# A change to a kernel

A Trainium2 kernel in raw Bass. Each change is traced through the code before it is run; then its result is given, and at the end why.

## The inputs

The reference program's inputs, by name, type and shape:

~~~text
x: float32 [2, 128, 512]
ctx_1024: float32 [2, 2048, 512]
mask_BxS2_bk0: bool [2, 2048]
L0_xattn_g1: float32 [512]
L0_xattn_b1: float32 [512]
L0_xattn_g2: float32 [512]
L0_xattn_b2: float32 [512]
L0_xattn_Wq: float32 [512, 1024]
L0_xattn_Wkv: float32 [512, 2048]
L0_xattn_Wout: float32 [1024, 512]
L0_attn_qw: float32 [512, 512]
L0_attn_kw: float32 [512, 512]
L0_attn_vw: float32 [512, 512]
L0_attn_ow: float32 [512, 512]
L0_ffn_Wg: float32 [512, 2048]
L0_ffn_bg: float32 [2048]
L0_ffn_Wu: float32 [512, 2048]
L0_ffn_bu: float32 [2048]
L0_ffn_Wd: float32 [2048, 512]
L0_ffn_bd: float32 [512]
L0_ffn_Wq: float32 [512, 512]
L0_ffn_keys: float32 [4, 64, 2, 64]
L0_ffn_down_embed: float32 [2048, 512]
L0_ffn_up_embed: float32 [2048, 512]
~~~

## The kernel

This version passes the check below. Parts that the changes do not touch are left out, as marked.

~~~python
from contextlib import ExitStack
import numpy as np
import concourse.bass as bass
from concourse import mybir
F32 = mybir.dt.float32
F32R = mybir.dt.float32r
U8 = mybir.dt.uint8
U32 = mybir.dt.uint32
ALU = mybir.AluOpType
ACT = mybir.ActivationFunctionType
AX = mybir.AxisListType
P = 128
EPS = 1e-5
HI, LO = 0, 1
def perceiver_layer(nc, x, ctx1024, mask, g1, b1, g2, b2, Wq, Wkv, Wout, qw, kw, vw, ow,
                    Wg, bg, Wu, bu, Wd, bd, fWq, keys, down, up, rope_cos, rope_sin, causal, select, out):
    B, L, D = x.shape
    N = ctx1024.shape[1]
    KD = D // P
    INNER = Wq.shape[1]
    DH = 64
    H = INNER // DH
# ... lines 23 to 25 left out
    HG = 4
    G = H // HG
    STEPS = B * H
    UNITS = B * G
# ... lines 30 to 40 left out
    with ExitStack() as stack:
        def sb(name, shape, dt=F32):
            return stack.enter_context(nc.sbuf_tensor(name, shape, dt))
        def sem(name):
            return stack.enter_context(nc.semaphore(name))
        W = sb("W", [P, 16384], F32R)
        with nc.sbuf_tensor("QA", [P, 8192], F32R) as QA:
            pass
        with nc.sbuf_tensor("OTA", [P, 4096], F32R) as OTA:
            pass
        tail = sb("tail", [P, 4096])
        late = sb("late", [P, 4096])
        with nc.sbuf_tensor("XS", [P, 4096], F32) as XS:
            pass
        XA = sb("XA", [P, 8192], F32R)
        KV = sb("KV", [P, 8192], F32R)
        raw = sb("raw", [P, 2048])
        work = sb("work", [P, 2048])
        xst = sb("xst", [P, CW])
        with nc.sbuf_tensor("xres", [P, B, D], F32) as xres:
            pass
        with nc.sbuf_tensor("QL", [P, 2048], F32R) as QL:
            pass
        PT = sb("PT", [P, 2, 2, CW], F32R)
        KLO = sb("KLO", [P, 2, 2, CW], F32R)
        O = sb("O", [P, B, INNER])
        ident = sb("ident", [P, P])
        vrow = sb("vrow", [48, P])
        vec = sb("vec", [P, 48])
        hbg = sb("hbg", [P, 16])
        mraw = sb("mraw", [P, CW], U8)
        st = sb("st", [P, 4, 6])
        mv = sb("mv", [P, 4, 2])
        rstd = sb("rstd", [P, 4])
        half = sb("half", [P, 4])
        mold = sb("mold", [P, B, H])
        mcur = sb("mcur", [P, 2, HG])
        negm = sb("negm", [P, 2, HG])
        dm = sb("dm", [P, 2, HG])
        alpha = sb("alpha", [P, 2, HG])
        rs = sb("rs", [P, 2, HG])
        lsum = sb("lsum", [P, B, H])
        small = sb("small", [P, 64])
        pS = stack.enter_context(nc.psum_tensor("pS", [P, 2, 512], F32))
        pJ = stack.enter_context(nc.psum_tensor("pJ", [P, 2, 512], F32))
        pT = stack.enter_context(nc.psum_tensor("pT", [P, 2, 512], F32))
        pV = stack.enter_context(nc.psum_tensor("pV", [P, 512], F32))
        pX = stack.enter_context(nc.psum_tensor("pX", [P, 512], F32))
        WKV = W[:, :].rearrange("p (s k n) -> p s k n", s=2, k=KD)
        WQ = KV[:, :].rearrange("p (s k n) -> p s k n", s=2, k=KD)
        QT = QA[:, :].rearrange("p (s h t) -> p s h t", s=2, h=H)
        QZ, QHL = 0, 1
        XT = XA[:, :].rearrange("p (c s k n) -> p c s k n", c=2, s=2, k=KD)
        KHH = KV[:, 0:4096].rearrange("p (c j h n) -> p c j h n", c=2, j=2, h=2)
        QLv = QL[:, :].rearrange("p (m t) -> p m t", m=H // 2)
        ROWS = (slice(0, DH), slice(DH, P))
        VT = KV[:, 4096:8192].rearrange("p (c s t n) -> p c s t n", c=2, s=2, t=NT)
        SP = work[:, 0:1024].rearrange("p (c n) -> p c n", c=2)
        MB = work[:, 1024:2048].rearrange("p (c n) -> p c n", c=2)
        pVh = pV[:, :].rearrange("p (h s e) -> p h s e", h=HG, s=2)
        rawc = raw[:, :].rearrange("p (t d) -> p t d", t=NT)
        Of = O[:, :, :].rearrange("p b n -> p (b n)")
        Kg1, Kb1, Kg2, Kb2, Kbg, Kbu = 0, 4, 8, 12, 16, 32
        d_x = sem("d_x"); d_vec = sem("d_vec"); d_wq = sem("d_wq"); d_wkv = [sem(f"d_wkv{k}") for k in range(4)]
# ... lines 105 to 111 stand in the diff
        s_qk = sem("s_qk"); s_ttr = sem("s_ttr"); s_negm = sem("s_negm"); s_exp = sem("s_exp")
        s_proj = sem("s_proj"); s_kvh = sem("s_kvh"); s_kvl = sem("s_kvl")
        s_tr = sem("s_tr"); s_pth = sem("s_pth"); s_ptl = sem("s_ptl"); s_pv = sem("s_pv")
        s_dmt = sem("s_dmt"); s_dm = sem("s_dm"); s_alpha = sem("s_alpha"); s_lt = sem("s_lt"); s_osc = sem("s_osc"); s_ohalf = sem("s_ohalf"); s_oadd = sem("s_oadd")
        d_w = [sem(f"d_w{i}") for i in range(4)]; d_key = sem("d_key"); d_rope = sem("d_rope"); d_sel = sem("d_sel"); d_out = sem("d_out"); d_bd = sem("d_bd"); d_down = [sem("d_down0"), sem("d_down1")]; s_eh = sem("s_eh"); s_el = sem("s_el")
        s_whi = sem("s_whi"); s_wlo = sem("s_wlo"); s_wuse = sem("s_wuse")
        s_src = sem("s_src")
        s_tt = sem("s_tt"); s_th = sem("s_th"); s_tl = sem("s_tl")
        s_dve = sem("s_dve"); s_ln = sem("s_ln"); s_pn = sem("s_pn")
        s_y = sem("s_y"); s_qkv = sem("s_qkv"); s_mx = sem("s_mx"); s_pn2 = sem("s_pn2"); s_ath = sem("s_ath"); s_atl = sem("s_atl")
        s_vh = sem("s_vh"); s_vl = sem("s_vl"); s_rope = sem("s_rope"); s_kz = sem("s_kz")
        s_sc = sem("s_sc"); s_sm = sem("s_sm"); s_se = sem("s_se"); s_pt2 = sem("s_pt2"); s_p2h = sem("s_p2h"); s_p2l = sem("s_p2l"); s_pv2 = sem("s_pv2")
        s_kt = sem("s_kt"); s_kh = sem("s_kh"); s_kl = sem("s_kl"); s_q2 = sem("s_q2"); s_q2h = sem("s_q2h"); s_q2l = sem("s_q2l"); s_sim = sem("s_sim")
        s_gu = sem("s_gu"); s_ge = sem("s_ge"); s_gur = sem("s_gur"); s_a = sem("s_a"); s_ah = sem("s_ah"); s_al = sem("s_al"); s_mo = sem("s_mo")
        s_dve2 = sem("s_dve2"); s_tk = sem("s_tk"); s_tke = sem("s_tke"); s_gn = sem("s_gn"); s_pl = sem("s_pl"); s_simc = sem("s_simc"); s_gt = sem("s_gt"); s_gh = sem("s_gh"); s_gl = sem("s_gl")
        s_selr = sem("s_selr"); s_iota = sem("s_iota")
        s_gd = sem("s_gd"); s_gexp = sem("s_gexp"); s_md = sem("s_md"); s_hs = sem("s_hs"); s_hs1 = sem("s_hs1"); s_dt = sem("s_dt"); s_dh = sem("s_dh"); s_dl = sem("s_dl")
        s_w = sem("s_w"); s_we = sem("s_we"); s_wr = sem("s_wr"); s_c = sem("s_c"); s_chi = sem("s_chi"); s_cl = sem("s_cl"); s_eo = sem("s_eo")
        s_ex = sem("s_ex"); s_exe = sem("s_exe"); s_fin = sem("s_fin")
        w4 = lambda w: w.rearrange("(k p) n -> p k n", p=P)
        blocks = [w4(Wout)[:, 0:4, :], w4(Wout)[:, 4:8, :], w4(qw), w4(kw), w4(vw), w4(ow), w4(fWq)]
        for f in range(4):
            blocks += [w4(Wg)[:, :, 512 * f:512 * f + 512], w4(Wu)[:, :, 512 * f:512 * f + 512],
                       w4(Wd)[:, 4 * f:4 * f + 4, :]]
        for f in range(4):
            blocks += [w4(down)[:, 4 * f:4 * f + 4, :], w4(up)[:, 4 * f:4 * f + 4, :]]
        NB = len(blocks)
        FB = 7
        EB = FB + 12
        is_down = lambda n: n >= EB and (n - EB) % 2 == 0
        n_split = lambda n: sum(not is_down(m) for m in range(n))
        stage_of = lambda n: 0 if n < 2 else n if n < 4 else 1 - n % 2
        users = lambda n: [m for m in range(n) if stage_of(m) == stage_of(n)]
        staged = lambda n: (raw[:, :], work[:, :], late[:, 0:2048], late[:, 2048:4096])[stage_of(n)]
        slot_of = lambda n: 5 if n == 0 else (n - 1) % 4 if n < FB else (2, 3, 0, 4, 1)[(n - FB) % 5]
        slot = lambda n, part: (XA[:, 4096:8192] if slot_of(n) == 4 else XA[:, 0:4096] if slot_of(n) == 5 else W[:, 4096 * slot_of(n):4096 * slot_of(n) + 4096])[
            :, 2048 * part:2048 * part + 2048]
        def wait_used(eng, n):
            kind, q = ((n - FB) % 3, (n - FB) // 3) if n < EB else ((n - EB) % 2, (n - EB) // 2)
            if n < 6:
                eng.wait_ge(s_wuse, n + 1)
            elif n == 6:
                eng.wait_ge(s_q2, 2)
            elif n < EB:
                eng.wait_ge(s_mo if kind == 2 else s_gu, 4 * q + 4)
            else:
                eng.wait_ge(s_eo if kind == 1 else s_w, 4 * q + 4)
        def slot_free(eng, n):
            before = [m for m in range(n) if slot_of(m) == slot_of(n)]
            if before or slot_of(n) == 4:
                wait_used(eng, before[-1] if before else 5)
            elif n > 0:
                eng.wait_ge(s_proj, LAT + STEPS * ROUNDS)
            else:
                eng.wait_ge(s_proj, LAT + STEPS * ROUNDS - STEPS // 2)
        slot4 = lambda n, part: slot(n, part).rearrange("p (k n) -> p k n", k=4)
        def wait_staged(eng, n):
            eng.wait_ge(d_w[stage_of(n)], 16 * (len(users(n)) + 1))
        OT = OTA[:, :].rearrange("p (s c t) -> p s c t", s=2, c=8)
        HT = XA[:, 0:2048].rearrange("p (s c t) -> p s c t", s=2, c=4)
        QTs = XA[:, 2048:4096].rearrange("p (s c t) -> p s c t", s=2, c=4)
        AT = XA[:, 4096:6144].rearrange("p (s c t) -> p s c t", s=2, c=4)
        VV = Of[:, 1024:2048].rearrange("p (b n) -> p b n", b=B)
        PV2 = tail[:, 0:1024].rearrange("p (c n) -> p c n", c=2)
# ... lines 176 to 186 left out
        s_passed = sem("s_passed")
# ... lines 188 to 221 left out
        def unit_of(u, first):
            return (u % B, u // B, u // B % 2) if first else (u // G, u % G, u % 2)
        LAT = G * HG
        def part_at(it, t, first, last):
            u, i = t // HG, t % HG
            if first and u < UNITS - 2:
                g, slot_ = u // B + 1, 2 * (u % B) + i // 2
                return (HG * g + slot_, slot_, g % 2, g, 1, True, HG * B * (g - 1)) if i % 2 else None
# ... lines 230 to 232 left out
            return (HG * (U + 1) + i - (STEPS - LAT), i, (u + 1) % 2, (u + 1) % G, (u + 1) // G % 2, False, HG * U)
# ... lines 234 to 239 left out
        def kv_copy(i, par, lat, s, op):
            src = pJ[:, i % 2, 0:T2 if lat else CW]
            if i < 2:
                for h, r in enumerate(ROWS):
# ... lines 244 to 252 left out
        def _(sp):
# ... lines 254 to 259 left out
            for k in range(KD):
# ... lines 261 to 301 left out
                    sp.wait_ge(s_tr, STEPS * (ROUNDS + 1))
                if n == 5:
                    sp.wait_ge(s_pv, STEPS * (ROUNDS + 1))
                    sp.dma_start(xres[:, :, :], x_v).then_inc(d_x, 16)
                if is_down(n):
                    q = (n - EB) // 2
                    for j in range(2):
                        if q == 0 and j == 0:
                            sp.wait_ge(s_wlo, n_split(users(n)[-1]) + 1)
                        elif q > 0:
                            sp.wait_ge(s_dt, 4 * q - 2 + 2 * j)
                        sp.dma_start(raw[:, 1024 * j:1024 * j + 1024].rearrange("p (k n) -> p k n", k=2),
                                     blocks[n][:, 2 * j:2 * j + 2, :]).then_inc(d_down[j], 16)
                    continue
                if n > EB + 3:
                    sp.wait_ge(s_el, n - EB - 3)
                elif users(n):
                    sp.wait_ge(s_wlo, n_split(users(n)[-1]) + 1)
                sp.dma_start(staged(n).rearrange("p (k n) -> p k n", k=4), blocks[n]).then_inc(d_w[stage_of(n)], 16)
            sp.wait_ge(s_fin, 1)
            sp.dma_start(out.rearrange("b p d -> p b d"), an).then_inc(d_out, 16)
            sp.wait_ge(d_out, 16)
        @block.gpsimd
        def _(pool):
            gp = nc.gpsimd
            gp.memset(half[:, :], -0.5).then_inc(s_zero, 1)
            gp.memset(ident[:, :], 0.0).then_inc(s_ident, 1)
            pool.wait_ge(s_ident, 1)
            gp.affine_select(out=ident[:, :], in_=ident[:, :], compare_op=ALU.not_equal, fill=1.0,
                             base=0, pattern=[[-1, P]], channel_multiplier=1).then_inc(s_ident, 1)
            gp.memset(QA[:, 0:4096].bitcast(U32), 0).then_inc(s_zero, 1)
            def rsqrt(n, ready, count, done):
                pool.wait_ge(ready, count)
                gp.tensor_scalar(rstd[:, 0:n], mv[:, 0:n, 1], EPS, None, ALU.add).then_inc(s_rst, 1)
                rs_count[0] += 1
                pool.wait_ge(s_rst, rs_count[0])
                gp.tensor_tensor(rstd[:, 0:n], rstd[:, 0:n], half[:, 0:n], ALU.pow).then_inc(done, 1)
            def split_lo(n):
                pool.wait_ge(s_whi, n_split(n) + 1)
                gp.tensor_tensor(slot(n, LO), staged(n), slot(n, HI).bitcast(F32), ALU.subtract).then_inc(s_wlo, 1)
            rs_count = [0]
            pool.wait_ge(s_zero, 1)
            rsqrt(2, s_stat, 1, s_lat)
            rsqrt(2, s_stat, 2, s_lat)
            def block_lo(e, k, c, n):
                pool.wait_ge(s_xh, e + 1)
                gp.tensor_tensor(XT[:, c, LO, k, 0:n], xst[:, 0:n], XT[:, c, HI, k, 0:n].bitcast(F32), ALU.subtract).then_inc(s_xT, 1)
            gp.memset(work[:, 1024:2048], 0.0).then_inc(s_zero, 1)
            for k in range(KD):
                pool.wait_ge(s_xh, k + 1)
                gp.tensor_tensor(XT[:, 1, LO, k, 0:T2], xst[:, T2 * (k % 2):T2 * (k % 2) + T2], XT[:, 1, HI, k, 0:T2].bitcast(F32),
                                 ALU.subtract).then_inc(s_xT, 1)
            for k in (0, 2, 3):
                pool.wait_ge(s_wkvh, k + 1)
                gp.tensor_tensor(WKV[:, LO, k, :], wkv_stage(k), WKV[:, HI, k, :].bitcast(F32), ALU.subtract).then_inc(s_wkvl, 1)
            def beside(q, i, par, g, c, lat, used):
                if i < 2:
                    w = T2 if lat else CW
                    pool.wait_ge(s_kvh, q + 1)
                    passed(pool)
                    for h in range(2):
                        pool.dma_start(KHH[ROWS[1 - h], par, i, h, 0:w], KHH[ROWS[h], par, i, h, 0:w]).then_inc(d_kd, 16)
            for j in range(2):
                pool.wait_ge(s_ql, 4 * j + 4)
# ... lines 366 to 374 stand in the diff
                gp.tensor_scalar(rstd[:, :], mv[:, :, 1], EPS, None, ALU.add).then_inc(s_rst, 1)
                pool.wait_ge(s_rst, r + 3)
                gp.tensor_tensor(rstd[:, :], rstd[:, :], half[:, :], ALU.pow).then_inc(s_lat, 1)
            def unit(it, u, first):
                b, g, _ = unit_of(u, first)
                par = u % 2
                U = UNITS * it + u
                hs = slice(HG * g, HG * g + HG)
                pool.wait_ge(s_negm, HG * U + HG)
                if not first:
                    gp.tensor_tensor(dm[:, par, :], mold[:, b, hs], mcur[:, par, :], ALU.subtract).then_inc(s_dmt, 1)
                    pool.wait_ge(s_dmt, U - UNITS + 1)
                passed(pool)
                gp.tensor_copy(mold[:, b, hs], mcur[:, par, :]).then_inc(s_dm, 1)
                pool.wait_ge(s_exp, HG * U + HG)
                if first:
                    gp.tensor_copy(lsum[:, b, hs], rs[:, par, :]).then_inc(s_osc, 1)
                else:
                    pool.wait_ge(s_alpha, U - UNITS + 1)
                    gp.tensor_tensor(lsum[:, b, hs], lsum[:, b, hs], alpha[:, par, :], ALU.mult).then_inc(s_lt, 1)
                    ov = O[:, b, 256 * g:256 * g + 256].rearrange("p (h e) -> p h e", h=HG)
                    gp.tensor_tensor(ov, ov, alpha[:, par, :].unsqueeze(2).broadcast_to([P, HG, DH]), ALU.mult)
                    pool.wait_ge(s_lt, U - UNITS + 1)
                    gp.tensor_tensor(lsum[:, b, hs], lsum[:, b, hs], rs[:, par, :], ALU.add).then_inc(s_osc, 1)
            def round_(it, first, last):
                for u in range(UNITS):
                    c = u // G
                    prep = (c == 0 and not first) or (c == 1 and not last)
                    r = 2 * it - 1 + c
                    for i in range(HG):
# ... lines 405 to 412 stand in the diff
                    unit(it, u, first)
                    if last and u == G:
                        split_lo(0)
            round_(0, True, False)
            with pool.Fori(1, ROUNDS) as it:
                round_(it, False, False)
            round_(ROUNDS, False, True)
            def row_rstd(i, b):
                pool.wait_ge(s_ln, 2 * i + b + 1)
                gp.tensor_scalar(rstd[:, b:b + 1], mv[:, b:b + 1, 1], EPS, None, ALU.add).then_inc(s_rst, 1)
                pool.wait_ge(s_rst, 2 + 2 * ROUNDS + 2 * i + b + 1)
                gp.tensor_tensor(rstd[:, b:b + 1], rstd[:, b:b + 1], half[:, b:b + 1], ALU.pow).then_inc(s_pn, 1)
            for n in range(1, 4):
                split_lo(n)
            for b in range(B):
                row_rstd(0, b)
            for n in range(4, FB + 2):
                split_lo(n)
            for b in range(B):
                row_rstd(1, b)
            pool.wait_ge(s_pv2, 8)
            gp.memset(KV[:, 0:1024].bitcast(U32), 0).then_inc(s_kz, 1)
            gp.iota(IOTA, [[1, NK]], base=0, channel_multiplier=0, allow_small_or_imprecise_dtypes=True)
            gp.iota(W8, [[-1, 8]], base=8, channel_multiplier=0, allow_small_or_imprecise_dtypes=True)
            gp.memset(delta[:, :], 0.0).then_inc(s_iota, 1)
            pool.wait_ge(s_iota, 1)
            gp.memset(delta[:, P - 1:P], 1.0).then_inc(s_iota, 1)
            split_lo(FB + 2)
            for ft in range(16):
                for n in tile_splits(ft):
                    split_lo(n)
            for e in range(ETS):
                pool.wait_ge(s_md, e + 1)
                gp.tensor_tensor(MW[:, 0:512], MW[:, 0:512], MW[:, 512:1024], ALU.add).then_inc(s_hs1, 1)
                pool.wait_ge(s_hs1, e + 1)
                if e >= 2:
                    pool.wait_ge(s_c, e - 1)
                gp.tensor_tensor(HS[:, e % 2, :], MW[:, 0:256], MW[:, 256:512], ALU.add).then_inc(s_hs, 1)
        @block.scalar
        def _(act):
            ac = nc.scalar
            act.wait_ge(s_vt, 1)
            ac.activation(vec[:, :], pX[:, 0:48], ACT.Copy).then_inc(s_vec, 1)
            act.wait_ge(s_vec, 1)
            ac.mul(hbg[:, :], vec[:, Kbg:Kbg + 16], 0.5)
            act.wait_ge(d_wq, 32)
            ac.activation(WQ[:, HI, 0:2, :], raw[:, :].rearrange("p (k n) -> p k n", k=2), ACT.Copy).then_inc(s_wqh, 1)
            ac.activation(WQ[:, HI, 2:4, :], O[:, :, :], ACT.Copy).then_inc(s_wqh, 1)
            def wkv_hi(k):
                act.wait_ge(d_wkv[k], 16)
                ac.activation(WKV[:, HI, k, :], wkv_stage(k), ACT.Copy).then_inc(s_wkvh, 1)
            def x_evac(e, k, c, kg, kb):
                act.wait_ge(s_xtr, e + 1)
                act.wait_ge(s_xT, e)
                for dst in (xst[:, :], XT[:, c, HI, k, :]):
                    last = ac.activation(dst, pX[:, :], ACT.Identity, bias=vec[:, kb:kb + 1], scale=vec[:, kg:kg + 1])
                last.then_inc(s_xh, 1)
            def split_hi(n, quarter=None):
                if not quarter:
                    wait_staged(act, n)
                    slot_free(act, n)
                cs = slice(0, 2048) if quarter is None else slice(512 * quarter, 512 * quarter + 512)
                ins = ac.activation(slot(n, HI)[:, cs], staged(n)[:, cs], ACT.Copy)
                if quarter in (None, 3):
                    ins.then_inc(s_whi, 1)
            for k in range(KD):
                act.wait_ge(s_xtr, k + 1)
                if k >= 2:
                    act.wait_ge(s_xT, k - 1)
                for dst in (xst[:, T2 * (k % 2):T2 * (k % 2) + T2], XT[:, 1, HI, k, 0:T2]):
                    last = ac.activation(dst, pL[k % 2][:, 0:T2], ACT.Identity, bias=vec[:, Kb2 + k:Kb2 + k + 1],
                                         scale=vec[:, Kg2 + k:Kg2 + k + 1])
                last.then_inc(s_xh, 1)
            wkv_hi(0)
            for m in range(H // 2):
                act.wait_ge(s_q, m + 1)
                if m == 0:
                    act.wait_ge(s_zero, 3)
                ac.activation(QT[0:DH, QZ, 2 * m, :], pJ[0:DH, m % 2, 0:T2], ACT.Copy)
                ac.activation(QT[DH:P, QZ, 2 * m + 1, :], pJ[DH:P, m % 2, 0:T2], ACT.Copy).then_inc(s_qh, 1)
                if m < 3:
                    wkv_hi(m + 1)
            def kv_hi(q, i, par, g, c, lat, used):
                act.wait_ge(s_proj, q + 1)
                if not (type(used) is int and used == 0):
                    act.wait_ge(s_qk if i < 2 else s_pv, used)
                kv_copy(i, par, lat, HI, lambda dst, src, hi: ac.activation(dst, src, ACT.Copy)).then_inc(s_kvh, 1)
            for i in range(HG):
                kv_hi(i, i, 0, 0, 1, True, 0)
            def round_(it, first, last):
                w = P if first else CW
                def pt_hi(t):
                    T = STEPS * it + t
# ... lines 506 to 511 stand in the diff
                        U = UNITS * it + u
                        act.wait_ge(s_dm, U + 1)
                        ac.activation(alpha[:, u % 2, :], dm[:, u % 2, :], ACT.Exp, scale=XSC).then_inc(s_alpha, 1)
                for t in range(STEPS):
                    u, i, c = t // HG, t % HG, t // (STEPS // 2)
                    par = u % 2
                    T = STEPS * it + t
                    act.wait_ge(s_negm, T + 1)
                    if i == 0 and not (first and u < 2):
                        act.wait_ge(s_osc, UNITS * it + u - 1)
                    ac.activation(SP[:, t % 2, 0:w], SP[:, t % 2, 0:w], ACT.Exp, bias=negm[:, par, i:i + 1],
                                  scale=XSC, accum_out=rs[:, par, i:i + 1]).then_inc(s_exp, 1)
                    part = part_at(it, t, first, last)
                    if part:
                        kv_hi(*part)
                    if i == 0 and u > 0:
                        rescale(u - 1)
                    if t > 0:
                        pt_hi(t - 1)
                    k = t % (STEPS // 2) - 7
                    if 0 <= k < KD and ((c == 0 and not first) or (c == 1 and not last)):
                        x_evac(4 + 4 * (2 * it - 1 + c) + k, k, 1 - c, Kg1 + k, Kb1 + k)
                    if last and STEPS // 2 <= t < STEPS // 2 + 4:
                        split_hi(0, t - STEPS // 2)
                    if last and t >= STEPS - 4 + 1:
                        split_hi(1, t - STEPS + 3)
                rescale(UNITS - 1)
                pt_hi(STEPS - 1)
            round_(0, True, False)
            with act.Fori(1, ROUNDS) as it:
                round_(it, False, False)
            round_(ROUNDS, False, True)
            split_hi(1, 3)
            split_hi(2)
            nb = [0]
            def transposed_hi(dst, b, c0=0):
                act.wait_ge(s_tt, nb[0] + 1)
                ac.activation(dst[:, HI, c0:c0 + 4, L * b:L * b + L], pT[:, nb[0] % 2, :].rearrange("p (c t) -> p c t", c=4),
                              ACT.Copy).then_inc(s_th, 1)
                nb[0] += 1
            for b in range(B):
                transposed_hi(OT, b)
                transposed_hi(OT, b, 4)
            split_hi(3)
            split_hi(4)
            def values_hi(b):
                if b == 0:
                    act.wait_ge(s_qkv, 3)
                else:
                    act.wait_ge(s_wuse, 5)
                ac.activation(VV[:, b, :], (pV, pX)[b][:, :], ACT.Copy).then_inc(s_vh, 1)
            def keys_hi(b):
                act.wait_ge(s_tt, nb[0] + 1)
                if b == 0:
                    act.wait_ge(s_kz, 1)
                for h in range(4):
                    rows = slice(SD * h, SD * h + SD)
                    last = ac.activation(KB[rows, HI, :, b, h, :], pT[rows, nb[0] % 2, :].rearrange("p (c t) -> p c t", c=4), ACT.Copy)
                last.then_inc(s_th, 1)
                nb[0] += 1
            transposed_hi(HT, 0)
            transposed_hi(HT, 1)
            split_hi(5)
            values_hi(0)
# ... lines 576 to 651 left out
                    ac.activation(ZS, ZS, ACT.Ln).then_inc(s_tke, 1)
                if j == 3:
                    act.wait_ge(s_tk, 3 * b + 3)
                    ac.activation(EXC, EXC, ACT.Exp).then_inc(s_tke, 1)
            def front(e):
                n = EB + 2 * (e // 4)
                act.wait_ge(s_dt, e + 1)
                if e % 4 == 0:
                    slot_free(act, n)
                ac.activation(slot(n, HI)[:, 512 * (e % 4):512 * (e % 4) + 512], pS[:, 0, :], ACT.Copy).then_inc(s_dh, 1)
                act.wait_ge(s_gd, e + 1)
                if e >= 1:
                    act.wait_ge(s_md, e)
                ac.activation(EW, pJ[:, :, :].rearrange("p a n -> p (a n)"), ACT.Exp).then_inc(s_gexp, 1)
            front(0)
            for e in range(ETS):
                if e + 1 < ETS:
                    front(e + 1)
                if e % 4 >= 2 and e < ETS - 4:
                    n, j = EB + 2 * (e // 4) + 3, e % 4 - 2
                    if j == 0:
                        wait_staged(act, n)
                        slot_free(act, n)
                    cs = slice(1024 * j, 1024 * j + 1024)
                    ac.activation(slot(n, HI)[:, cs], staged(n)[:, cs], ACT.Copy).then_inc(s_eh, 1)
                act.wait_ge(s_w, e + 1)
                if e >= 1:
                    act.wait_ge(s_c, e)
                ac.activation(WE, pS[:, 1, 0:T2], ACT.Tanh, scale=0.5).then_inc(s_we, 1)
                act.wait_ge(s_c, e + 1)
                if e >= 2:
                    act.wait_ge(s_eo, e - 1)
                ac.activation(GT[:, e % 2, HI, :], WC[:, e % 2, :], ACT.Copy).then_inc(s_chi, 1)
        @block.vector
        def _(dve):
            ve = nc.vector
            links = [0]
            def link(ins):
                links[0] += 1
                ins.then_inc(s_ch, 1)
                dve.wait_ge(s_ch, links[0])
            def low(dst, src, hi):
                return ve.tensor_tensor(dst, src, hi.bitcast(F32), ALU.subtract)
            dve.wait_ge(d_x, 16)
            for i, src in enumerate((xres, SP)):
                for b in range(B):
                    last = ve.bn_stats(st[:, b, :], src[:, b, :])
                link(last)
                for b in range(B):
                    last = ve.bn_aggr(mv[:, b, :], st[:, b, :])
                last.then_inc(s_stat, 1)
                dve.wait_ge(s_lat, i + 1)
                dve.wait_ge(s_stat, i + 1)
                for b in range(B):
                    last = ve.tensor_scalar(SP[:, b, :], src[:, b, :], mv[:, b, 0:1], rstd[:, b:b + 1], ALU.subtract, ALU.mult)
                if i == 0:
                    link(last)
                else:
                    last.then_inc(s_latn, 1)
            for j in range(2):
                dve.wait_ge(s_wqh, j + 1)
                src = (raw[:, :].rearrange("p (k n) -> p k n", k=2), O[:, :, :])[j]
                low(WQ[:, LO, 2 * j:2 * j + 2, :], src, WQ[:, HI, 2 * j:2 * j + 2, :]).then_inc(s_wql, 1)
            for m in range(H // 2):
# ... lines 716 to 721 stand in the diff
            def kv_lo(q, i, par, g, c, lat, used):
                dve.wait_ge(s_kvh, q + 1)
                kv_copy(i, par, lat, LO, low).then_inc(s_kvl, 1)
            for i in range(HG):
                kv_lo(i, i, 0, 0, 1, True, 0)
            def round_(it, first, last):
                w = P if first else CW
                def pt_lo(t):
                    dve.wait_ge(s_pth, STEPS * it + t + 1)
                    low(PT[:, t % 2, LO, 0:w], pT[:, t % 2, 0:w], PT[:, t % 2, HI, 0:w]).then_inc(s_ptl, 1)
                def add_output(u):
                    U = UNITS * it + u
                    b, g, _ = unit_of(u, first)
                    o = O[:, b, 256 * g:256 * g + 256].rearrange("p (h e) -> p h e", h=HG)
                    dve.wait_ge(s_pv, HG * U + HG)
                    dve.wait_ge(s_osc, U + 1)
                    if first:
                        ve.tensor_copy(o, pVh[:, :, HI, :]).then_inc(s_ohalf, 1)
                    else:
                        ve.tensor_tensor(o, pVh[:, :, HI, :], o, ALU.add).then_inc(s_ohalf, 1)
                    dve.wait_ge(s_ohalf, U + 1)
                    ve.tensor_tensor(o, pVh[:, :, LO, :], o, ALU.add).then_inc(s_oadd, 1)
                for t in range(STEPS):
                    u, i, c = t // HG, t % HG, t // (STEPS // 2)
                    b, g, _ = unit_of(u, first)
                    par = u % 2
                    T = STEPS * it + t
                    prep = (c == 0 and not first) or (c == 1 and not last)
                    r = 2 * it - 1 + c
                    dve.wait_ge(s_qk, T + 1)
                    if not (first and t < 2):
                        dve.wait_ge(s_tr, T - 1)
                    if i == 0 and not (first and u < 2):
                        dve.wait_ge(s_dm, UNITS * it + u - 1)
                    if t % 16 == 0 and not first:
                        dve.wait_ge(s_mb, 2 * it - 1 + c)
                    passed(dve)
                    ve.tensor_tensor_reduce(out=SP[:, t % 2, 0:w], in0=pS[:, t % 2, 0:w], in1=MB[:, c, 0:w], scale=1.0,
                                            scalar=-3e38 if first else mold[:, b, HG * g + i:HG * g + i + 1],
                                            op0=ALU.add, op1=ALU.max, accum_out=mcur[:, par, i:i + 1]).then_inc(s_ttr, 1)
                    dve.wait_ge(s_ttr, T + 1)
                    ve.tensor_scalar(negm[:, par, i:i + 1], mcur[:, par, i:i + 1], -XSC, None, ALU.mult).then_inc(s_negm, 1)
                    if i == 1 and u > 0:
                        add_output(u - 1)
                    part = part_at(it, t, first, last)
                    if part:
                        kv_lo(*part)
                    if t > 0:
                        pt_lo(t - 1)
                    if prep and t % 16 < NT:
                        if t % 16 == 0:
                            dve.wait_ge(d_raw, 16 * r + 16)
                        ve.bn_stats(st[:, t % 16, :], rawc[:, t % 16, :]).then_inc(s_bn, 1)
                        if t % 16 == NT - 1:
                            dve.wait_ge(s_bn, NT * r + NT)
                            passed(dve)
                            for k in range(NT):
                                ins = ve.bn_aggr(mv[:, k, :], st[:, k, :])
                            ins.then_inc(s_stat, 1)
                    if prep and t % 16 in (4, 5):
                        if t % 16 == 4:
                            dve.wait_ge(s_stat, r + 3)
                            dve.wait_ge(s_lat, r + 3)
                            passed(dve)
# ... lines 786 to 790 left out
                    if prep and t % 16 == 6:
# ... lines 792 to 1043 left out
        def _(pe):
# ... lines 1045 to 1054 left out
            for k in range(KD):
# ... lines 1056 to 1060 left out
            pe.wait_ge(s_xT, KD)
            pe.wait_ge(s_wql, 2)
            for m in range(H // 2):
                if m >= 2:
                    pe.wait_ge(s_ql, m - 1)
                for k in range(KD):
                    last = product(pJ[:, m % 2, 0:T2], lambda s: WQ[:, s, k, P * m:P * m + P],
                                   lambda s: XT[:, 1, s, k, 0:T2], k == 0, k == KD - 1)
                last.then_inc(s_q, 1)
            def project(q, i, par, g, c, lat, used):
                if not (type(q) is int and q < 2):
                    pe.wait_ge(s_kvl, q - 1)
                if i < 2:
                    w = T2 if lat else CW
                    for k in range(KD):
                        last = product(pJ[:, i % 2, 0:w], lambda s: WKV[:, s, k, P * (2 * g + i):P * (2 * g + i + 1)],
                                       lambda s: XT[:, c, s, k, 0:w], k == 0, k == KD - 1)
                else:
                    for n, t in enumerate([i - 2] if lat else [2 * i - 4, 2 * i - 3]):
                        for k in range(KD):
                            last = product(pJ[:, i % 2, 256 * n:256 * n + 256],
                                           lambda s: XT[:, c, s, k, P * t:P * t + P],
                                           lambda s: WKV[:, s, k, INNER + 256 * g:INNER + 256 * g + 256], k == 0, k == KD - 1)
                last.then_inc(s_proj, 1)
            pe.wait_ge(s_ql, H // 2)
            pe.wait_ge(s_wkvl, KD - 1)
            pe.wait_ge(s_wkvl1, 1)
            for i in range(HG):
                project(i, i, 0, 0, 1, True, 0)
            def round_(it, first, last_round):
                w = P if first else CW
                tiles = w // P
                def transpose_p(t):
                    T = STEPS * it + t
                    pe.wait_ge(s_exp, T + 1)
                    if not (first and t < 2):
                        pe.wait_ge(s_ptl, T - 1)
                    for n in range(tiles):
                        last = te.transpose(pT[:, t % 2, P * n:P * n + P], SP[:, t % 2, P * n:P * n + P], ident[:, :])
                    last.then_inc(s_tr, 1)
                def values(t):
                    u, i = t // HG, t % HG
                    T = STEPS * it + t
                    U = UNITS * it + u
                    pe.wait_ge(s_ptl, T + 1)
                    b, g, par = unit_of(u, first)
                    if i == 0:
                        pe.wait_ge(s_kvl, HG * g + HG if first else HG * U + HG - (STEPS - LAT))
                        if not (first and u == 0):
                            pe.wait_ge(s_oadd, U)
                    for n in range(tiles):
                        for s in (HI, LO):
                            last = te.matmul(pVh[:, i, :, :], PT[:, t % 2, s, P * n:P * n + P],
                                             VT[:, par, :, b if first else n, DH * i:DH * i + DH],
                                             start=n == 0 and s == HI, stop=n == tiles - 1 and s == LO)
                    last.then_inc(s_pv, 1)
                for t in range(STEPS):
                    u, i, c = t // HG, t % HG, t // (STEPS // 2)
                    b, g, par = unit_of(u, first)
                    T = STEPS * it + t
                    if i % 2 == 0:
                        pe.wait_ge(s_kvl, HG * g + i // 2 + 1 if first else T + i // 2 - i + 1 - (STEPS - LAT))
                    if not (first and t < 2):
                        pe.wait_ge(s_ttr, T - 1)
# ... lines 1125 to 1131 stand in the diff
                    te.matmul(pS[:, t % 2, 0:w], QT[:, QZ, h, cols], KLO[:, par, i // 2, n], start=False, stop=True).then_inc(s_qk, 1)
                    part = part_at(it, t, first, last_round)
                    if part:
                        if i == 0 and u == G - 1 and not first:
                            pe.wait_ge(s_xT, 8 * it + 4)
                        if i == 0 and u == UNITS - 1:
                            pe.wait_ge(s_xT, 8 * it + 8)
                        project(*part)
                    k = t % (STEPS // 2) - 7
                    if 0 <= k < KD and ((c == 0 and not first) or (c == 1 and not last_round)):
                        r = 2 * it - 1 + c
                        if k == 0:
                            pe.wait_ge(s_norm, r + 1)
                        pe.wait_ge(s_xh, 4 + 4 * r + k)
                        for n in range(NT):
                            last = te.transpose(pX[:, P * n:P * n + P], rawc[:, n, P * k:P * k + P], ident[:, :])
                        last.then_inc(s_xtr, 1)
                    if t >= 1:
                        transpose_p(t - 1)
                    if t >= 2:
                        values(t - 2)
                transpose_p(STEPS - 1)
                values(STEPS - 2)
                values(STEPS - 1)
            round_(0, True, False)
            with pe.Fori(1, ROUNDS) as it:
                round_(it, False, False)
            round_(ROUNDS, False, True)
            pe.wait_ge(s_ptl, STEPS * (ROUNDS + 1))
            pe.wait_ge(s_oadd, UNITS * (ROUNDS + 1))
            nb = [0]
            def transpose_rows(src, b, ready, count, c0=0):
                pe.wait_ge(ready, count)
                if nb[0] >= 2:
                    pe.wait_ge(s_tl, nb[0] - 1)
                for c in range(4):
                    last = te.transpose(pT[:, nb[0] % 2, P * c:P * c + P], src[:, b, P * (c0 + c):P * (c0 + c) + P], ident[:, :])
                last.then_inc(s_tt, 1)
                nb[0] += 1
            def weight_ready(n):
                if n > EB + 1:
                    pe.wait_ge(s_el, n - EB - 1)
                else:
                    pe.wait_ge(s_wlo, n_split(n) + 1)
            def rows(dst, src, b, n, k0=0, start=True, stop=True):
                for k in range(4):
                    last = product(dst, lambda s: src[:, s, k0 + k, L * b:L * b + L], lambda s: slot4(n, s)[:, k, :],
                                   start and k == 0, stop and k == 3)
                return last
            for b in range(B):
                transpose_rows(O, b, s_src, b + 1)
                transpose_rows(O, b, s_src, b + 1, 4)
            for b in range(B):
                pe.wait_ge(s_tl, 2 * b + 2)
                for n in range(2):
                    weight_ready(n)
                    last = rows(pS[:, b, :], OT, b, n, 4 * n, n == 0, n == 1)
                    if b == 1:
                        last.then_inc(s_wuse, 1)
                    elif n == 1:
                        last.then_inc(s_y, 1)
            def project_rows(m, b):
                weight_ready(2 + m)
                rows((pS[:, b, :], pJ[:, b, :], (pV, pX)[b][:, :])[m], HT, b, 2 + m).then_inc(s_wuse if b == 1 else s_qkv, 1)
# ... lines 1196 to 1388 left out
~~~

## The check

Each version is built for the chip and then run in the instruction-level simulator with its race detector on. The run must end, and the outputs must be finite and agree with the reference within bounds. A version can fail by a data race, a semaphore race, a deadlock, NaN or inf, wrong values, a read of memory that it has not written, or a refusal by the build. The simulator fills memory that was never written with NaN and refuses most reads of bytes that still belong to an earlier tile. The race detector takes semaphore waits and drains, with what follows from them, as order. Queue order serves between TensorE's matmuls and transposes, except in the row-tile case below; on another engine it does not order a compute instruction's write after an earlier compute instruction's read, whatever the distance. It also counts as data races, when nothing orders them, two engines on one PSUM bank and 32-partition quadrant, reads included; two matmuls from different row tiles of one tiling mode into one bank and quadrant; and two Pool instructions in which different Q7 cores both read or both write the same 16 partitions, the cores being counted from each operand's start partition. A wait on an engine's compute instruction covers its earlier compute instructions. Most reads of SBUF or PSUM bytes last written under another tensor's name are refused, padding included.

## Change 1, to the kernel above

~~~diff
--- before.py
+++ after.py
@@ -105,7 +105,7 @@
         d_raw = sem("d_raw"); d_kd = sem("d_kd"); d_q = [sem("d_q0"), sem("d_q1")]; d_mask = sem("d_mask")
         s_ident = sem("s_ident"); s_zero = sem("s_zero"); s_vt = sem("s_vt"); s_vec = sem("s_vec")
         s_wqh = sem("s_wqh"); s_wql = sem("s_wql"); s_wkvh = sem("s_wkvh"); s_wkvl = sem("s_wkvl"); s_wkvl1 = sem("s_wkvl1")
-        s_q = sem("s_q"); s_qh = sem("s_qh"); s_ql = sem("s_ql")
+        s_q = sem("s_q"); s_qh = sem("s_qh"); s_qhl = sem("s_qhl"); s_ql = sem("s_ql")
         s_stat = sem("s_stat"); s_rst = sem("s_rst"); s_lat = sem("s_lat"); s_latn = sem("s_latn"); s_bn = sem("s_bn"); s_ch = sem("s_chain")
         s_norm = sem("s_norm"); s_xtr = sem("s_xtr"); s_xh = sem("s_xh"); s_xT = sem("s_xT")
         s_mb = sem("s_mb")
@@ -366,9 +366,9 @@
                 heads = QT.rearrange("p s (m h) t -> p s m h t", h=2)[:, :, 4 * j:4 * j + 4]
                 for h in range(2):
                     pool.dma_start(heads[ROWS[1 - h], QHL, :, h, :], QLv[ROWS[h], 4 * j:4 * j + 4, :]).then_inc(d_q[j], 16)
-                    pool.dma_start(heads[ROWS[h], QHL, :, h, :], heads[ROWS[h], QZ, :, h, :]).then_inc(d_q[j], 16)
-            for i in range(2):
-                beside(i, i, 0, 0, 1, True, 0)
+                if j == 0:
+                    for i in range(2):
+                        beside(i, i, 0, 0, 1, True, 0)
             def chunk_rstd(r):
                 pool.wait_ge(s_stat, r + 3)
                 passed(pool)
@@ -405,8 +405,8 @@
                         part = part_at(it, HG * u + i, first, last)
                         if part:
                             beside(*part)
-                    if prep and u % G in (1, 2):
-                        for k in ((0,), (1, 2, 3))[u % G - 1]:
+                        k = HG * (u % G) + i - 7
+                        if prep and 0 <= k < KD:
                             block_lo(4 + 4 * r + k, k, 1 - c, CW)
                     if prep and u % G == 0:
                         chunk_rstd(r)
@@ -506,6 +506,8 @@
                     act.wait_ge(s_tr, T + 1)
                     if not (first and t < 2):
                         act.wait_ge(s_pv, T - 1)
+                    else:
+                        act.wait_ge(d_q[t], 32)
                     ac.activation(PT[:, t % 2, HI, 0:w], pT[:, t % 2, 0:w], ACT.Copy).then_inc(s_pth, 1)
                 def rescale(u):
                     if not first:
@@ -716,6 +718,9 @@
                 dve.wait_ge(s_qh, m + 1)
                 low(QLv[0:DH, m, :], pJ[0:DH, m % 2, 0:T2], QT[0:DH, QZ, 2 * m, :])
                 low(QLv[DH:P, m, :], pJ[DH:P, m % 2, 0:T2], QT[DH:P, QZ, 2 * m + 1, :]).then_inc(s_ql, 1)
+                for h in range(2):
+                    last = ve.tensor_copy(QT[ROWS[h], QHL, 2 * m + h, :], QT[ROWS[h], QZ, 2 * m + h, :].bitcast(F32))
+                last.then_inc(s_qhl, 1)
                 if m == 1:
                     dve.wait_ge(s_wkvh, 2)
                     low(WKV[:, LO, 1, :], wkv_stage(1), WKV[:, HI, 1, :]).then_inc(s_wkvl1, 1)
@@ -1125,7 +1130,8 @@
                     if i == 0:
                         pe.wait_ge(d_kd, 64 * (g + 1) if first else 64 * (UNITS * it + u - (UNITS - G) + 1))
                         if first and t % (STEPS // 2) == 0:
-                            pe.wait_ge(d_q[c], 64)
+                            pe.wait_ge(d_q[c], 32)
+                            pe.wait_ge(s_qhl, 4 * c + 4)
                     h, cols = HG * g + i, slice(L * b, L * b + L)
                     n = cols if first else slice(0, CW)
                     te.matmul(pS[:, t % 2, 0:w], QT[:, QHL, h, cols], KHH[:, par, i // 2, i % 2, n], start=True, stop=False)
~~~

### Trace

1. Hunks in order.
 - Semaphores: `s_qhl` is added.
 - Pool prologue: the two QZ-to-QHL DMAs per `j` go, so `d_q[j]` ends at 32 instead of 64. The two `beside` calls move between `j=0` and `j=1`.
 - Pool round: `block_lo` moves into the `i` loop with `k = HG * (u % G) + i - 7`.
 - ACT `pt_hi`: in round 0, `t` of 0 and 1 wait `d_q[t]` for 32.
 - DVE query loop: two `tensor_copy` per `m` write QHL and increment `s_qhl`.
 - PE: the wait becomes `d_q[c]` 32 plus `s_qhl` `4 * c + 4`.

2. Sizes. `O` is [P, B, INNER] and `Of[:, 1024:2048]` splits by B=2, which fits INNER=1024, so H=16, G=4, STEPS=32, UNITS=8. T2=256 and CW=512. One extra semaphore and no extra memory.

3. Are the new copies legal and complete? For m=3, h=1 the copy reads `QT[64:128, QZ, 7, :]` as F32 and writes `QT[64:128, QHL, 7, :]` as F32R. Both are SBUF on the same partitions, and the element size is 4 bytes. The source was written by the ACT copy that increments `s_qh`, and the DVE has waited `s_qh` at m+1. The increment sits on the h=1 copy, and a wait on it covers the h=0 copy. The removed DMA moved `heads[ROWS[h], QZ, :, h, :]` to the same place, so the bytes are the same.

4. Do the copies collide with the remaining DMAs into QHL? The DMA writes `heads[ROWS[1 - h], QHL, :, h, :]`: for even heads partitions 64-127, for odd heads 0-63. The copy writes the opposite half of each head. The two are disjoint.

5. Does PE see complete QHL data? In round 0, `unit_of` gives g=u//2. Steps 0-15 use heads 0-7, which are m=0..3, needing `s_qhl` 4 and `d_q[0]`. Steps 16-31 use heads 8-15, needing `s_qhl` 8 and `d_q[1]`. The waits stand at t=0 and t=16, where i=0 and `t % 16 == 0`. Two DMAs give 16 each, so 32 is the full count; the Trainium skill's DMA page says only the full count shows that data landed, and 32 is the total of both. Closed by count.

6. Does the inserted DVE work disturb `pJ`? At m=2 PE waits `s_ql` 1, which is on the second `low` of m=0, the last DVE reader of that bank. The copies after it touch only SBUF. The ACT read of the bank precedes `s_qh`, hence the DVE read. No bank conflict arises.

7. QHL is now written at m=0 instead of after `s_ql` 4. Could earlier content of QA[:, 4096:8192], which occupies the place of `late`, still be in use? The obvious candidate is `wkv_stage(k)`, whose definition is left out. In the passing code the Pool DMAs into QHL followed Pool reads of stages 0, 2 and 3 with no wait on `s_wkvl`, and nothing before `s_ql` 4 waits for those reads, so those stages in QHL would already race. Stage 1 is different: its DVE read at m=1 precedes `s_ql` 4, so the old code would have protected it there, while the new m=0 copy of heads 0 and 1 would not. Nothing printed places stage 1 there; this remains an unseen residue, and the printed lines show no earlier user.

8. QL and PT. `QL` is released at the place where `PT` (2048 words) is allocated. Then `PT[:, 0, HI, 0:128]` covers QL words 0-127 (m=0), `PT[:, 0, LO]` starts at 512 (m=2), `PT[:, 1, HI]` at 1024 (m=4) and `PT[:, 1, LO]` at 1536 (m=6). The `j=0` DMAs read m=0..3 and the `j=1` DMAs m=4..7. Does `pt_hi(1)` overwrite QL while the later `j=1` DMA reads it? `act.wait_ge(d_q[t], 32)` with t=1 waits exactly that pair, and t=0 waits the first. DVE `pt_lo` follows `s_pth`, so it inherits the order. Later PT writes follow in ACT and PE chains. Both slots are protected by the right member.

9. Deadlock from moving `beside` before the `j=1` DMAs? `beside(0)` and `beside(1)` wait `s_kvh` 1 and 2. These need ACT `kv_hi` after `s_proj` 1 and 2, which need PE past `s_ql` 8, `s_wkvl` 3 and `s_wkvl1` 1. DVE raises `s_ql` with no wait on Pool's `d_q`; Pool raised the `s_wkvl` counts before this loop. `project` with q<2 has no `s_kvl` wait. So Pool passes, then finds `s_ql` 8 met and issues `j=1`. ACT's wait in `pt_hi(1)` comes after its own `kv_hi` calls. No cycle. The body of `passed` is left out, but its order of calls on Pool is unchanged.

10. KHH lies over WQ HI. The early `beside` DMAs write after `s_kvh`, itself after projections that PE issued behind all WQ matmuls. PE in-order completion, as the TensorE page of the Trainium skill states, makes `s_proj` cover those reads.

11. `block_lo` mapping. With u%4=1, i=3 gives k=0; u%4=2, i=0,1,2 give k=1,2,3; i=3 gives 4 and is skipped. u%4=0 gives at most -4, and u%4=3 starts at 5. Each k runs once, in order, so `s_xT` increments keep their order and count. The first trip is round 0, u=5, i=3, e=4; the middle trips have u=1,2 and 5,6 with symbolic r; the last round omits c=1 through `prep`.

12. Can the earlier `block_lo` block a `beside` that its own producer needs? Take t=8, k=1. ACT at t=8 does exp, `kv_hi`, rescale of the previous unit, `pt_hi(7)`, then `x_evac`. Pool at that point has finished `unit` for u%4=1, so `s_dm` and `s_osc` of it are supplied. PE's `d_kd` wait at t=8 uses DMAs issued during the previous unit. ACT itself waits `s_xT` for the previous block, which Pool now issues without a later `beside` in front. The Pool order at each t is `beside`, then `block_lo`, the same as ACT's `kv_hi`, then `x_evac`. At t=9 and t=10 it repeats. DVE at t=9 needs `s_osc` of u-1, already issued. Consistent.

13. Does the earlier LO write overtake PE reads of XT? Pool waits `s_xh`, ACT waits `s_xtr`, and PE raises that after `project(*part)` of the same step. The parts at t%16=7..10 read the other `c`. The chain is the same as before; `xst` is protected by `act.wait_ge(s_xT, e)`.

14. Weighing. The riskiest new access is the ACT write to `PT[:, 1, HI]` over QL, closed by the `d_q[1]` wait; next is the early DVE write of QHL, closed among printed users by disjoint halves and `s_qhl`. Only the unseen location of stage 1 leaves doubt, which would appear as a data race. The forecast is a pass.

Verdict before the run: it passes the check (chance of passing: 77 in 100).

### Result

The version passed the check.

## Why change 1 passed

A near version failed with a data race:

~~~text
RaceCondition: Single-core race (core 0)
WRITE(PT) without proper synchronization with prior op READ(QL) that updates d_q1 to 16, but this WRITE only waited on d_q1 >= 0. The prior op is SDMA packets on SWDGE queue 0 (qPoolDynamic) engines 0,1,2,3,4,5,6,7,8,9,10,11,12,13,14,15 (#6 on engine 0).
Prior Instruction I-240 :  PL DMACopy wait:S[s_ql]>=8 out=[dt.float32r@QA_set+530432:[[8192, 64], [512, 4], [1, 256]]] in=[dt.float32r@QL_set+1024:[[2048, 64], [256, 4], [1, 256]]] queue=qPoolDynamic mode=Copy oob_is_err=True cce_op=AluOpType.bypass single_packet=False ant_dge_precooked=False  update:S[d_q1]+=16
[cut]
~~~

From that version to this one:

~~~diff
--- before.py
+++ after.py
@@ -507,4 +507,6 @@
                     if not (first and t < 2):
                         act.wait_ge(s_pv, T - 1)
+                    else:
+                        act.wait_ge(d_q[t], 32)
                     ac.activation(PT[:, t % 2, HI, 0:w], pT[:, t % 2, 0:w], ACT.Copy).then_inc(s_pth, 1)
                 def rescale(u):
~~~

The change could most easily have broken on `QL`, whose place `PT` reuses. `PT[:, 1, HI, 0:128]` starts at word 1024, where the `j == 1` DMAs read `QLv[ROWS[h], 4:8, :]`.

In the old order both `beside` calls came after those DMAs. PE's `d_kd` wait at t=0 therefore covered later transfers on the same Pool queue, and the Trainium skill's DMA page says that when a later descriptor on one engine's queue completes, an earlier one has finished reading. That is the likely protection there; no run isolates it. The change puts `beside` before `j == 1`, so `d_kd` no longer vouches for those reads, and PE waits `d_q[1]` only at t=16.

The new `act.wait_ge(d_q[t], 32)` closes the gap. At t=1 it holds ACT until both `j == 1` DMAs (16 each) are done. DVE's LO write follows through `s_pth`, and later ACT writes follow in program order behind the wait. For t=0, PE's `d_q[0]` wait already covers the first pair.

The near version lacks exactly these two lines. Its message names WRITE(PT) against READ(QL), with the write waiting only on `d_q1 >= 0`. I-240 has `wait:S[s_ql]>=8` and `QL_set+1024`, which is the `j == 1`, h=0 DMA. The deciding rule is that a write over bytes a DMA still reads needs a wait that covers that read, here the full completion count of both `j == 1` DMAs; the message and the DMA page agree.

On a chip. No chip run of this version is shown, and a pass in the simulator leaves that open.

The trace in hindsight. The forecast was right. Step 8 decided it: it laid `PT` over `QL` word by word and matched slot 1 to `d_q[1]`, the very pair the near version's message names. It did not say that the old order likely protected the pair through `d_kd`.



Step 7 rested on the left-out definition of `wkv_stage`; the pass settles, for the simulator, that the early QHL copies meet no unordered earlier user. Step 9 left the body of `passed` unseen; the pass shows that no deadlock arises in the run.

To carry over. When DMAs on one queue are reordered, look for memory reuse that a later DMA's completion wait had been covering, and check that each buffer laid over a DMA's source still has a wait that covers that read, such as one for that DMA's own full count.
